# A change to a kernel

A Trainium2 kernel in raw Bass. Each change is traced through the code before it is run; then its result is given, and at the end why.

## The inputs

From the reference program:

~~~python
kernel_name = 'mk_sandwich_d1_jaxref_r8_7fdab2'
_drawn_inputs = setup_inputs
def setup_inputs(seed: int=0):
    np.random.seed(seed)
    _w = jnp.asarray
    def _L0_attn_setup():
        import jax, jax.numpy as jnp
        import numpy as np
        B, T, C, R = (8, 128, 128, 64)
        EPS = 1e-05
        key = jax.random.key(seed)
        ks = jax.random.split(key, 8)
        x = jax.random.normal(ks[0], (B, T, C), dtype=jnp.float32)
        W_attn = jax.random.normal(ks[1], (3 * C, C), dtype=jnp.float32) * 0.02
        W_proj = jax.random.normal(ks[2], (C, C), dtype=jnp.float32) * 0.02
        lora_attn_A = jax.random.normal(ks[3], (C, R), dtype=jnp.float32) * 0.02
        lora_attn_B = jax.random.normal(ks[4], (R, 3 * C), dtype=jnp.float32) * 0.02
        lora_proj_A = jax.random.normal(ks[5], (C, R), dtype=jnp.float32) * 0.02
        lora_proj_B = jax.random.normal(ks[6], (R, C), dtype=jnp.float32) * 0.02
        bn_gamma = jnp.ones((3 * C,), dtype=jnp.float32)
        bn_beta = jnp.zeros((3 * C,), dtype=jnp.float32)
        return {'x': x, 'W_attn': W_attn, 'W_proj': W_proj, 'lora_attn_A': lora_attn_A, 'lora_attn_B': lora_attn_B, 'lora_proj_A': lora_proj_A, 'lora_proj_B': lora_proj_B, 'bn_gamma': bn_gamma, 'bn_beta': bn_beta}
    _L0_attn_in = _L0_attn_setup()
    def _L0_ffn_setup():
        import jax, jax.numpy as jnp
        import numpy as np
        E = 16
        F_C = 2.0
        D = 128
        I = 4 * D
        IS = 2 * D
        B, S = (4, 128)
        key = jax.random.key(seed)
        ks = jax.random.split(key, 8)
        w = 0.02
        return {'hidden_states': jax.random.normal(ks[0], (B, S, D), dtype=jnp.float32), 'gate_w': jax.random.normal(ks[1], (E, D), dtype=jnp.float32) * w, 'Wg': jax.random.normal(ks[2], (E, I, D), dtype=jnp.float32) * w, 'Wu': jax.random.normal(ks[3], (E, I, D), dtype=jnp.float32) * w, 'Wd': jax.random.normal(ks[4], (E, D, I), dtype=jnp.float32) * w, 'Sg': jax.random.normal(ks[5], (IS, D), dtype=jnp.float32) * w, 'Su': jax.random.normal(ks[6], (IS, D), dtype=jnp.float32) * w, 'Sd': jax.random.normal(ks[7], (D, IS), dtype=jnp.float32) * w}
    _L0_ffn_in = _L0_ffn_setup()
    _d = {'L0_attn_x': _L0_attn_in['x'], 'L0_attn_W_attn': _L0_attn_in['W_attn'], 'L0_attn_W_proj': _L0_attn_in['W_proj'], 'L0_attn_lora_attn_A': _L0_attn_in['lora_attn_A'], 'L0_attn_lora_attn_B': _L0_attn_in['lora_attn_B'], 'L0_attn_lora_proj_A': _L0_attn_in['lora_proj_A'], 'L0_attn_lora_proj_B': _L0_attn_in['lora_proj_B'], 'L0_attn_bn_gamma': _L0_attn_in['bn_gamma'], 'L0_attn_bn_beta': _L0_attn_in['bn_beta'], 'L0_ffn_gate_w': _L0_ffn_in['gate_w'], 'L0_ffn_Wg': _L0_ffn_in['Wg'], 'L0_ffn_Wu': _L0_ffn_in['Wu'], 'L0_ffn_Wd': _L0_ffn_in['Wd'], 'L0_ffn_Sg': _L0_ffn_in['Sg'], 'L0_ffn_Su': _L0_ffn_in['Su'], 'L0_ffn_Sd': _L0_ffn_in['Sd']}
    _x0 = _d['L0_attn_x']
    _d['L0_attn_x'] = jax.random.normal(jax.random.fold_in(jax.random.key(seed), 1), (16, 256, 128), dtype=_x0.dtype)
    del _x0
    return _d
def setup_inputs(seed=0):
    import zlib
    import numpy as np
    out = dict(_drawn_inputs(seed))
    spreads = {'L0_attn_bn_gamma': (1.0, 0.2), 'L0_attn_bn_beta': (0.0, 0.1)}
    factors = {}
    for name, (base, spread) in spreads.items():
        noise = np.random.default_rng([zlib.crc32(name.encode()), seed]).standard_normal(out[name].shape)
        drawn = base * np.exp(spread * noise) if base else spread * noise
        out[name] = jnp.asarray(drawn.astype(out[name].dtype))
    for name, factor in factors.items():
        out[name] = (out[name] * factor).astype(out[name].dtype)
    return out
~~~

## The kernel

This version passes the check below. Parts that the changes do not touch are left out, as marked.

~~~python
from contextlib import ExitStack
import concourse.bass as bass
from concourse import mybir
F32 = mybir.dt.float32
BF16 = mybir.dt.bfloat16
F16 = mybir.dt.float16
I32 = mybir.dt.int32
ALU = mybir.AluOpType
ACT = mybir.ActivationFunctionType
AX = mybir.AxisListType.X
P = 128
EPS = 1e-5
MASKED = -1.0e30
ds = bass.ds
def pipeline(eng, body, steps, lo, hi, turn=2):
    for n in range(lo):
        body(n // turn, n % turn)
    with eng.Fori(lo // turn, hi // turn) as h:
        for k in range(turn):
            body(h, k)
    for n in range(hi, steps):
        body(n // turn, n % turn)
def stage(h, k, behind, count, turn=2):
    n = turn * h + k - behind
    if isinstance(n, int) and not 0 <= n < count:
        return None
    return n, h + (k - behind) // turn, (k - behind) % turn
def need(eng, semaphore, value):
    if not isinstance(value, int) or value > 0:
        eng.wait_ge(semaphore, value)
def build(nc, x, low_rank_in, attn_w_in, ffn_w_in, w_experts, out):
    TOK = x.shape[0]
    D = x.shape[1]
    NT = TOK // P
    B = TOK // 256
    R = low_rank_in.shape[0]
    E = w_experts.shape[0]
    CAP = TOK * 2 // E
    NS = CAP // P
    IC = w_experts.shape[2] // (3 * P)
    GU = 2 * IC * P
    SC = (ffn_w_in.shape[1] - E) // (3 * P)
    NG = TOK // 512
    NCH = TOK // P
    ROW = D + E
    DIGITS = 15
    FOUR_BIT = 21
    LEFT = (2 * DIGITS - 2 - FOUR_BIT) // 2 + 1
    UPPER = DIGITS - 8
    SIGNED = 3
    UP64 = 2.0 ** 64
    SCALE = float(D) ** -0.5
    W_UP = 64.0
    XB, OB, AHEAD = 4, 4, 4
    assert D == P and CAP == 512 and E * 8 == P and NCH * E == 512 and NG * 2 == DIGITS + 1
    table = nc.dram_tensor("token_table", [TOK, ROW], F32, kind="Internal").ap()
    SHARES = ((0, 2, 4, 6, 8, 10, 12, 14), (1, 3, 5, 7, 9, 11, 13, 15))
    NPL = len(SHARES)
    planes = [nc.dram_tensor(f"ffn_plane{m}", [TOK, D], F32, kind="Internal").ap() for m in range(NPL)]
    def plane_of(n):
        return [m for m in range(NPL) if n in SHARES[m]][0]
    def opens(n):
        return n == SHARES[plane_of(n)][0]
    def written_before(n):
        share = SHARES[plane_of(n)]
        return share[share.index(n) - 1]
    def closing(m):
        return SHARES[m][-1]
    with ExitStack() as ctx:
        def sb(name, shape, dt=F32):
            return ctx.enter_context(nc.sbuf_tensor(name, shape, dt))
        def sem(name):
            return ctx.enter_context(nc.semaphore(name))
        bank = [ctx.enter_context(nc.psum_tensor(f"bank{i}", [P, 512], F32)) for i in range(8)]
        x_sb = sb("x_sb", [P, NT, D])
        xT = sb("xT", [P, TOK])
        ident = sb("ident", [P, P])
        ident16 = sb("ident16", [P, P], BF16)
        causal = sb("causal", [P, 384], BF16)
        ones16 = sb("ones16", [P, P], F16)
        before = sb("before", [P, P], F16)
# ... lines 82 to 190 left out
        early = sb("early", [P, 4 * SC, 512])
        sgelu, sup = early[:, 0:SC, :], early[:, SC:2 * SC, :]
        shid = early[:, 2 * SC:4 * SC, :].rearrange("p (k c) n -> p k c n", k=2)
        hsum = xn[:, :, :, :].rearrange("p g i d -> p (g i d)")[:, 0:TOK].rearrange("p (t d) -> p t d", d=D)
        arrived = [xT[:, :].rearrange("p (t d) -> p t d", d=D),
                   early[:, :, :].rearrange("p c n -> p (c n)").rearrange("p (t d) -> p t d", d=D)]
# ... lines 197 to 273 left out
        sh_out_copied = sem("sh_out_copied")
        zeros_set = sem("zeros_set")
        zeroed = sem("zeroed")
        plane_loaded = [[sem(f"plane_loaded{i}_{seg}") for seg in range(4)] for i in range(2)]
        plane_added = sem("plane_added")
        place_step = sem("place_step")
        places_ready = sem("places_ready")
# ... lines 281 to 301 left out
        tail_done = sem("tail_done")
        tail_scaled = sem("tail_scaled")
        eo_scaled = sem("eo_scaled")
        scattered = [sem(f"scattered{i}") for i in range(OB)]
        sum_loaded = [sem(f"sum_loaded{i}") for i in range(4)]
        fin_step = sem("fin_step")
        fin_var = sem("fin_var")
        fin_pow = sem("fin_pow")
        fin_shift = sem("fin_shift")
        fin_normed = sem("fin_normed")
        fin_ready_pool = sem("fin_ready_pool")
        fin_ready_dve = sem("fin_ready_dve")
        stored = sem("stored")
        PER_MAX, PER_IDX = 2, 3
        PLACES = 4
        FIRST, PER = 12, 3
        SOFT = ((0, 3 * NT // 4), (3 * NT // 4, NT))
        SOFT_STEP = B + 3
        A_STEPS, A_LO, A_HI = B + 7, 8, B - 2
        def expert(n):
            return n if 0 <= n < E else None
        x_v = x.rearrange("(t q) d -> q t d", q=P)
        out_v = out.rearrange("(t q) d -> q t d", q=P)
        planes_v = [a.rearrange("(q t) d -> q t d", q=P) for a in planes]
        table_v = table.rearrange("(t q) r -> q t r", q=P)
        zeros = hid[:, 0, 0:2, :].rearrange("p c n -> p (c n)")
        LAST = ((0, 4), (4, 12), (12, 20), (20, 28), (28, 32))
        LAST_LOADS = ((0, 4), (4, 12), (12, 20), (20, 32))
        ON_DVE = (1, 5, 9, 13, 15)
        def normed(g, i, width):
            return xn[:, ds(g, 1), i, 0:width].rearrange("p a d -> p (a d)")
        block = ctx.enter_context(nc.Block())
        @block.sync
        def _(sp):
            for g in range(NG):
                if g >= 4:
                    sp.wait_ge(x_loaded[g % 4], 16 * (g // 4))
                sp.dma_start(x_sb[:, 4 * g:4 * g + 4, :], x_v[:, 4 * g:4 * g + 4, :]).then_inc(x_loaded[g % 4], 16)
            for e in range(2):
                sp.dma_start(w_gu[:, e, :], w_experts[e, :, 0:GU]).then_inc(gu_loaded[e], 16)
            for e in range(2):
                sp.dma_start(w_down[:, e, :], w_experts[e, :, GU:]).then_inc(down_loaded[e], 16)
            def load_now(n, k):
                need(sp, vals_done, n - 1)
                sp.dma_start(xT_now[:, k, :], xT[:, ds(256 * n, 256)]).then_inc(xT_now_loaded[k], 16)
            def body(h, k):
                if s := stage(h, k, -1, B):
                    load_now(s[0], s[2])
                if s := stage(h, k, 4, B):
                    n, _, kk = s
                    sp.wait_ge(xr_ready, n + 1)
                    sp.dma_start(table_v[:, ds(2 * n, 2), 0:D], xr[:, kk, :, :]).then_inc(xr_stored[kk], 16)
                if s := stage(h, k, 5, B):
                    n, _, kk = s
                    sp.wait_ge(xrT_ready, n + 1)
                    sp.dma_start(xT[:, ds(256 * n, 256)], xrT[:, kk, :]).then_inc(xrT_kept[kk], 16)
            def zero(m, lo, hi):
                rows = planes[m].rearrange("(q r) d -> q (r d)", q=P).rearrange("q (b n) -> q b n", n=1024)
                sp.dma_start(rows[:, lo:hi, :], zeros.unsqueeze(1).to_broadcast([P, hi - lo, 1024])).then_inc(zeroed, 16)
            sp.wait_ge(xT_ready, NG)
            load_now(0, 0)
            pipeline(sp, body, A_STEPS, A_LO, A_HI)
            for p in range(2):
                sp.wait_ge(soft_dve[p], 5)
            sp.dma_start(table_v[:, :, D:ROW], score[:, :, :]).then_inc(score_stored, 16)
            sp.wait_ge(score_stored, 16)
            sp.dma_start(chunked[:, :, :],
                         table.rearrange("(p j) r -> p j r", j=32)[:, :, D:ROW]).then_inc(chunks_loaded, 16)
            sp.wait_ge(zeros_set, 1)
            for m in range(NPL):
                for b in range(2):
                    zero(m, 2 * b, 2 * b + 2)
            def load_plane(m):
                n, k = closing(m), m % 2
                sp.wait_ge(scattered[n % OB], 16 * NS * (n // OB + 1))
                need(sp, plane_added, 4 * (m - 1))
                for seg in range(4):
                    t = slice(8 * seg, 8 * seg + 8)
                    sp.dma_start(arrived[k][:, t, :], planes_v[m][:, t, :]).then_inc(plane_loaded[k][seg], 16)
            for e in range(2, E + 1):
                if e < E:
                    sp.wait_ge(gu_hi_ready, e - 1)
                    sp.wait_ge(gu_lo_ready, e - 1)
                    sp.dma_start(w_gu[:, e % 2, :], w_experts[e, :, 0:GU]).then_inc(gu_loaded[e % 2], 16)
                if e > 2:
                    sp.wait_ge(eo_done, e - 2)
                    sp.dma_start(w_down[:, (e - 1) % 2, :], w_experts[e - 1, :, GU:]).then_inc(down_loaded[(e - 1) % 2], 16)
                for m in range(NPL - 1):
                    if e == closing(m) + 6:
                        load_plane(m)
            for m in range(NPL - 1):
                if closing(m) + 6 > E:
                    load_plane(m)
            sp.wait_ge(scattered[(E - 1) % OB], 16 * NS * (E // OB))
            sp.wait_ge(plane_added, 4 * (NPL - 2))
            for i, (lo, hi) in enumerate(LAST_LOADS):
                sp.dma_start(arrived[(NPL - 1) % 2][:, lo:hi, :], planes_v[NPL - 1][:, lo:hi, :]).then_inc(sum_loaded[i], 16)
            for g in range(NG):
                on_dve = sum(p < 2 * g + 2 for p in ON_DVE)
                sp.wait_ge(fin_ready_pool, 2 * g + 2 - on_dve)
                need(sp, fin_ready_dve, on_dve)
                sp.dma_start(out_v[:, 4 * g:4 * g + 4, :], x_sb[:, 4 * g:4 * g + 4, :]).then_inc(stored, 16)
            sp.wait_ge(stored, 16 * NG)
        @block.gpsimd
        def _(pool):
            done = [0]
            def step(ins):
                done[0] += 1
                ins.then_inc(consts_step, 1)
                pool.wait_ge(consts_step, done[0])
            def diagonal(tile, value, base, fill_where=ALU.not_equal):
                return nc.gpsimd.affine_select(out=tile, in_=tile, compare_op=fill_where, fill=value, base=base,
                                               pattern=[[-1, tile.shape[-1]]], channel_multiplier=1)
            step(nc.gpsimd.memset(neg_half[:], -0.5))
            step(nc.gpsimd.memset(ident[:], 0.0))
            step(diagonal(ident[:, :], 1.0, 0))
            step(nc.gpsimd.tensor_copy(ident16[:], ident[:]))
            step(nc.gpsimd.memset(causal[:], 0.0))
            for lo in (0, 256):
# ... lines 421 to 424 left out
            def first(h, k):
                if s := stage(h, k, 0, NG):
                    g = s[0]
                    pool.wait_ge(ln1_var, g + 1)
                    need(pool, ln1_done_act, 2 * (g - 1))
                    nc.gpsimd.tensor_tensor(rstd[:, k, :], veps[:, k, :], neg_half[:, 0:4],
                                            ALU.pow).then_inc(ln1_rstd, 1)
# ... lines 432 to 463 left out
            def body(h, k):
# ... lines 465 to 472 left out
                if s := stage(h, k, 4, B):
# ... lines 474 to 477 left out
                    nc.gpsimd.tensor_tensor(xr[:, kk, :, :], x_sb[:, ds(2 * n, 2), :],
                                            mv2[:, 1 - kk, :, 0:1].to_broadcast([P, 2, D]),
                                            ALU.subtract).then_inc(xr_less_mean, 1)
                    pool.wait_ge(xr_less_mean, n + 1)
                    pool.wait_ge(norm_pow, n + 2)
                    nc.gpsimd.tensor_tensor(xr[:, kk, :, :], xr[:, kk, :, :],
                                            rstd2[:, 1 - kk, 2:4].unsqueeze(2).to_broadcast([P, 2, D]),
                                            ALU.mult).then_inc(xr_ready, 1)
                if s := stage(h, k, 2, B + 2):
# ... lines 487 to 508 left out
            def gather(n):
                k = n % XB
                pool.wait_ge(idx_step, PER_IDX * (n + 1))
                if n >= XB:
                    pool.wait_ge(xg_turned, n - XB + 1)
                    pool.wait_ge(kept, n - XB + 1)
                pool.sem_inc(pool_waited, 1)
                for t in range(NS):
                    nc.gpsimd.indirect_dma_start(
                        out=xg[:, k, t, :], out_offset=None, in_=table[:, :],
                        in_offset=bass.IndirectOffsetOnAxis(ap=idx[:, n, t:t + 1], axis=0)).then_inc(gathered[k], 16)
            def scatter(n):
                k = n % OB
                if n == 0:
                    pool.wait_ge(zeroed, 32 * NPL)
                if n % PLACES == 0:
                    pool.wait_ge(places_ready, n // PLACES + 1)
# ... lines 526 to 531 left out
                for t in range(NS):
                    if n == E - 1:
                        pool.wait_ge(tail_scaled, t + 1)
                    nc.gpsimd.indirect_dma_start(
                        out=planes[plane_of(n)][:, :],
                        out_offset=bass.IndirectOffsetOnAxis(ap=place[:, n, t:t + 1], axis=0),
                        in_=eo[:, k, t, :], in_offset=None,
                        compute_op=ALU.bypass if opens(n) else ALU.add).then_inc(scattered[k], 16)
            for b in range(2):
                pool.wait_ge(xr_stored[b], 16 * (B // 2))
# ... lines 542 to 548 left out
            def last_pow(n):
                lo, hi = LAST[n]
                pool.wait_ge(fin_var, n + 1)
                nc.gpsimd.tensor_tensor(fin_rstd[:, lo:hi], fin_veps[:, lo:hi], neg_half[:, 0:hi - lo],
                                        ALU.pow).then_inc(fin_pow, 1)
            def last_adds(n):
                lo, hi = LAST[n]
                for p in range(lo // 2, hi // 2):
                    if p not in ON_DVE:
                        pool.wait_ge(fin_normed, 2 * p + 2)
                        t = slice(2 * p, 2 * p + 2)
                        nc.gpsimd.tensor_tensor(x_sb[:, t, :], x_sb[:, t, :], hsum[:, t, :],
                                                ALU.add).then_inc(fin_ready_pool, 1)
# ... lines 562 to 567 left out
        def _(pe):
            pe.wait_ge(consts_ready, 1)
            def prepare(part):
                if part == 0:
                    pe.wait_ge(attn_loaded, 16 * 2)
                    nc.tensor.matmul(bank[3][:, 0:384], ident[:, :], wa[:, :], start=True, stop=False)
                    nc.tensor.matmul(bank[3][:, 0:384], aat[:, :], ab[:, :], start=False, stop=True).then_inc(prep_pe, 1)
                    nc.tensor.matmul(bank[4][:, 0:D], ident[:, :], wp[:, :], start=True, stop=False)
                    nc.tensor.matmul(bank[4][:, 0:D], pat[:, :], pb[:, :], start=False, stop=True).then_inc(prep_pe, 1)
                elif part == 1:
                    pe.wait_ge(prep_act, 2)
# ... lines 579 to 581 left out
                    last.then_inc(prep_pe, 1)
                    nc.tensor.transpose(bank[6][:, 0:P], wmp[:, :], ident[:, :]).then_inc(prep_pe, 1)
                else:
                    pe.wait_ge(prep_act, 4)
# ... lines 586 to 630 left out
            def body(h, k):
                s0, s1, s2 = stage(h, k, 0, B), stage(h, k, 1, B), stage(h, k, 2, B)
                if s0:
# ... lines 634 to 639 left out
                    nc.tensor.matmul(sp_bank[:, P:384], zT[:, kk, P:256], xT[:, ds(256 * n, 256)],
                                     start=False, stop=True).then_inc(scores_done, 1)
                if s2:
                    n, _, kk = s2
# ... lines 644 to 649 left out
                    nc.tensor.matmul(bank[5 + kk][:, P:256], probsT[:, kk, 256:384], vals[:, kk, P:256],
                                     start=False, stop=True).then_inc(f_done, 1)
                if s1:
                    n, _, kk = s1
# ... lines 654 to 694 left out
            def turn_queries(n):
                need(pe, z_copied, n)
                need(pe, xrT_ready, n - 6)
                nc.tensor.matmul(bank[0][:, 0:256], mix[:, :], xT[:, ds(256 * n, 256)],
                                 start=True, stop=True).then_inc(z_done, 1)
# ... lines 700 to 712 left out
            def out_half(g, a):
                if a == 0:
                    pe.wait_ge(sh_hid, SC * (g + 1))
                    need(pe, sh_out_copied, g)
                for j in range(2 * a, 2 * a + 2):
                    for c in range(SC):
                        last = nc.tensor.matmul(bank[5][:, j * D:(j + 1) * D],
                                                shid[:, g % 2, c, j * P:(j + 1) * P], sd[:, c, :],
                                                start=c == 0, stop=c == SC - 1)
                if a == 1:
                    last.then_inc(sh_out_done, 1)
            def sum_counts(i):
                pe.wait_ge(counted, i + 1)
                if i >= SIGNED:
                    pe.wait_ge(counted_act, i - SIGNED + 1)
                nc.tensor.matmul(bank[6][:, 0:7], same_expert[:, :], count[:, :],
                                 start=True, stop=True).then_inc(counts_summed, 1)
            def shared(g):
                for c in range(SC):
                    if SC * g + c == DIGITS:
                        pe.wait_ge(rank_dve, 1)
                        nc.tensor.transpose(bank[0][:, 0:E], least_wide[0:E, :], ident[0:E, 0:E]).then_inc(rank_pe, 1)
                    if g < NG:
                        cols = slice(512 * g, 512 * g + 512)
# ... lines 737 to 753 left out
            pe.wait_ge(rank_dve, 11)
            base_wide = chunk_base[:, :].unsqueeze(2).to_broadcast([P, E, 32])
            for i, a in enumerate((above_sum[:, :, :], equal_taken[:, :, :], base_wide)):
                last = nc.tensor.matmul(bank[0][:, :].rearrange("p (e j) -> p e j", j=32), differ[:, :], a,
# ... lines 758 to 764 left out
            def look_up(n):
                pe.wait_ge(started_ready, n + 1)
                if n >= 1:
                    pe.wait_ge(idx_step, PER_IDX * n)
                for t in range(NS):
                    last = nc.tensor.matmul(bank[0][:, t * 33:t * 33 + 33], started[:, n % 2, t * P:(t + 1) * P],
                                            rank_steps[:, n, :], start=True, stop=True)
                last.then_inc(looked_up, 1)
            def turn_tokens(n):
                k = n % XB
                pe.wait_ge(gathered[k], 16 * NS * (n // XB + 1))
                if n >= 1:
                    pe.wait_ge(xgT_lo_ready, n)
                for t in range(NS):
                    last = nc.tensor.transpose(bank[1][:, t * P:(t + 1) * P], xg[:, k, t, 0:D], ident[:, :])
                last.then_inc(xg_turned, 1)
            def product(dst, k, c):
                cols = slice(c * P, (c + 1) * P)
                nc.tensor.matmul(dst, w_gu_hi[:, k, cols], xgT_hi[:, k, :], start=True, stop=False)
                nc.tensor.matmul(dst, w_gu_hi[:, k, cols], xgT_lo[:, k, :], start=False, stop=False)
                return nc.tensor.matmul(dst, w_gu_lo[:, k, cols], xgT_hi[:, k, :], start=False, stop=True)
            def gate_up(n, c):
                if c == 0:
                    pe.wait_ge(gu_lo_ready, n + 1)
                    pe.wait_ge(gu_hi_ready, n + 1)
                    pe.wait_ge(xgT_hi_ready, n + 1)
                    pe.wait_ge(xgT_lo_ready, n + 1)
                need(pe, gelu_done, IC * n + c - 1)
                product(bank[2 + c % 2][:, :], n % 2, c).then_inc(gate_done, 1)
                need(pe, hid_done, IC * n + c - 1)
                product(bank[4 + c % 2][:, :], n % 2, IC + c).then_inc(up_done, 1)
            def down(n):
# ... lines 797 to 801 left out
                for t in range(NS):
                    made = bank[2 + t][:, 0:D] if tail else bank[6 + k][:, t * D:(t + 1) * D]
                    for c in range(IC):
                        last = nc.tensor.matmul(made, hid[:, k, c, t * P:(t + 1) * P],
# ... lines 806 to 816 left out
                    gate_up(n, 0)
                if n >= 1:
                    down(n - 1)
                if n < E:
                    gate_up(n, 1)
                if n + 1 < E:
                    turn_tokens(n + 1)
                if n < E:
                    gate_up(n, 2)
                if n + AHEAD + 1 < E:
                    look_up(n + AHEAD + 1)
                if n < E:
                    gate_up(n, 3)
            pe.wait_ge(eo_scaled, E - 1)
            pe.wait_ge(tail_scaled, NS)
            def sum_before(b):
                if b % 2 == 0:
                    pe.wait_ge(plane_added, 4 * (NPL - 2) + b // 2 + 1)
                nc.tensor.matmul(bank[b][:, :], ident[:, :], hsum[:, 4 * b:4 * b + 4, :], start=True, stop=False)
            for b in range(4):
                sum_before(b)
            for i, (lo, hi) in enumerate(LAST_LOADS):
                pe.wait_ge(sum_loaded[i], 16)
                for b in range(lo // 4, hi // 4):
                    nc.tensor.matmul(bank[b][:, :], ident[:, :], arrived[(NPL - 1) % 2][:, 4 * b:4 * b + 4, :],
                                     start=False, stop=True).then_inc(summed, 1)
                    if b + 4 < 8:
                        sum_before(b + 4)
        @block.scalar
        def _(act):
            act.dma_start(low_rank[:, :], low_rank_in).then_inc(attn_loaded, 16)
            act.dma_start(attn_w[:, :], attn_w_in).then_inc(attn_loaded, 16)
            act.dma_start(ffn_w[:, :], ffn_w_in).then_inc(ffn_loaded, 16)
            def prepare(part):
                if part == 0:
                    act.wait_ge(prep_pe, 2)
                    nc.scalar.activation(wm_raw[:, :], bank[3][:, 0:384], ACT.Copy).then_inc(prep_act, 1)
                    nc.scalar.activation(wmp[:, :], bank[4][:, 0:D], ACT.Copy).then_inc(prep_act, 1)
                elif part == 1:
                    act.wait_ge(prep_pe, 4)
                    nc.scalar.activation(wmT[:, :].rearrange("p (r k) -> p k r", k=3),
                                         bank[5][:, 0:384].rearrange("p (k r) -> p k r", k=3),
                                         ACT.Copy).then_inc(prep_act, 1)
                    nc.scalar.activation(wmpT[:, :], bank[6][:, 0:P], ACT.Copy).then_inc(prep_act, 1)
                else:
                    act.wait_ge(prep_pe, 6)
                    nc.scalar.activation(wn[:, :, :], bank[3][:, 0:384].rearrange("p (k r) -> p k r", k=3),
# ... lines 864 to 917 left out
            def soft_exponents(p):
                act.wait_ge(soft_dve[p], 2)
                lo, hi = SOFT[p]
                nc.scalar.activation(logit[:, lo:hi, :], logit[:, lo:hi, :], ACT.Exp).then_inc(soft_exp[p], 1)
            def copy_queries(n, k):
                act.wait_ge(z_done, n + 1)
                need(act, scores_done, n - 1)
                nc.scalar.activation(zT[:, k, :], bank[0][:, 0:256], ACT.Identity,
                                     bias=mix_bias[:, 0:1]).then_inc(z_copied, 1)
# ... lines 927 to 932 left out
            def count_signs(i):
                k = i % 2
                act.wait_ge(search_step, FIRST + PER * i)
                nc.scalar.activation(below[:, :], cand[:, k, 3:4].bitcast(F32), ACT.Copy, scale=UP64).then_inc(below_ready, 1)
                act.wait_ge(below_ready, i - SIGNED + 1)
                nc.scalar.activation(signs[:, :], by_expert[:, :], ACT.Sign, bias=below[:, 0:1],
                                     scale=UP64 * (1.0 - 2.0 ** -24), accum_out=count[:, 2:3]).then_inc(counted_act, 1)
            def shared(g):
# ... lines 941 to 949 left out
                if g >= 1:
                    act.wait_ge(sh_out_done, g)
                    nc.scalar.activation(hsum[:, 4 * (g - 1):4 * g, :], bank[5][:, :].rearrange("p (j d) -> p j d", d=D),
                                         ACT.Copy).then_inc(sh_out_copied, 1)
            for g in range(NG):
                shared(g)
            def weights_hi(n):
                k = n % 2
                act.wait_ge(gu_loaded[k], 16 * (n // 2 + 1))
                need(act, up_done, IC * (n - 1))
                nc.scalar.activation(w_gu_hi[:, k, :], w_gu[:, k, :], ACT.Copy, scale=W_UP).then_inc(gu_hi_ready, 1)
            def tokens_hi(n):
                act.wait_ge(xg_turned, n + 1)
                need(act, up_done, IC * (n - 1))
                nc.scalar.activation(xgT_hi[:, n % 2, :], bank[1][:, :], ACT.Copy).then_inc(xgT_hi_ready, 1)
            def gelus(n, c):
                act.wait_ge(gate_done, IC * n + c + 1)
                need(act, hid_done, IC * n + c - 1)
                nc.scalar.activation(gelu[:, c % 2, :], bank[2 + c % 2][:, :], ACT.Gelu,
                                     scale=1.0 / W_UP).then_inc(gelu_done, 1)
# ... lines 970 to 990 left out
        def _(dve):
            nc.vector.memset(xn[:, :, :, D:D + 1], 1.0).then_inc(ln1_step, 1)
            nc.vector.memset(stat2[:, :, :, :], 1.0).then_inc(ln1_step, 1)
            nc.vector.memset(zeros, 0.0).then_inc(zeros_set, 1)
            LN1 = 8
            def stats(h, j, k):
# ... lines 997 to 1012 left out
            def shift_and_norm(g, k, i):
                if i == 0:
                    dve.wait_ge(ln1_rstd, g + 1)
                    need(dve, ln1_done_act, 2 * (g - 1))
                    nc.vector.scalar_tensor_tensor(out=shiftm[:, k, :], in0=mv[:, k, :, 0], scalar=-1.0,
                                                   in1=rstd[:, k, :], op0=ALU.mult, op1=ALU.mult).then_inc(ln1_shift, 1)
                nc.vector.tensor_scalar(normed(g, i, D), x_sb[:, ds(4 * g + i, 1), :].rearrange("p a d -> p (a d)"),
                                        mv[:, k, i, 0:1], rstd[:, k, i:i + 1], ALU.subtract,
                                        ALU.mult).then_inc(ln1_done, 1)
# ... lines 1022 to 1056 left out
            dve.wait_ge(fold_dve, 12)
            nc.vector.tensor_copy(bv_wide[:, :], bn[:, 7, 2:3].to_broadcast([P, P])).then_inc(fold_dve, 1)
            dve.wait_ge(fold_pe, 4)
            nc.vector.tensor_scalar(mix[:, :], bank[3][:, 0:D], -SCALE, None, ALU.mult).then_inc(fold_dve, 1)
# ... lines 1061 to 1110 left out
            def soft_less_max(p):
                lo, hi = SOFT[p]
                dve.wait_ge(logits_done, hi // 2)
                lg = bank[(7, 1)[p]][:, 0:(hi - lo) * E].rearrange("p (t e) -> p t e", e=E)
                nc.vector.tensor_reduce(rmax[:, lo:hi], lg, AX, ALU.max).then_inc(soft_dve[p], 1)
                dve.wait_ge(soft_dve[p], 1)
                nc.vector.tensor_tensor(logit[:, lo:hi, :], lg, rmax[:, lo:hi].unsqueeze(2).to_broadcast([P, hi - lo, E]),
                                        ALU.subtract).then_inc(soft_dve[p], 1)
            def soft_divide(p):
                lo, hi = SOFT[p]
                dve.wait_ge(soft_exp[p], 1)
                nc.vector.tensor_reduce(rsum[:, lo:hi], logit[:, lo:hi, :], AX, ALU.add).then_inc(soft_dve[p], 1)
                dve.wait_ge(soft_dve[p], 3)
                nc.vector.reciprocal(rinv[:, lo:hi], rsum[:, lo:hi]).then_inc(soft_dve[p], 1)
                dve.wait_ge(soft_dve[p], 4)
                nc.vector.tensor_tensor(score[:, lo:hi, :], logit[:, lo:hi, :],
                                        rinv[:, lo:hi].unsqueeze(2).to_broadcast([P, hi - lo, E]),
                                        ALU.mult).then_inc(soft_dve[p], 1)
# ... lines 1129 to 1185 left out
            def ranks():
                nc.vector.tensor_copy(least_wide[0:E, :],
                                      cand[0:E, 1, 0:1].bitcast(F32).to_broadcast([E, P])).then_inc(rank_dve, 1)
                dve.wait_ge(rank_pe, 1)
                nc.vector.tensor_copy(least[:, :], bank[0][:, 0:E]).then_inc(rank_dve, 1)
                dve.wait_ge(rank_dve, 2)
                dve.wait_ge(chunks_loaded, 16)
                ch = chunked[:, :, :].rearrange("p j e -> p e j")
                lw = least[:, :].unsqueeze(2).to_broadcast([P, E, 32])
                nc.vector.tensor_tensor(above[:, :, :], ch, lw, ALU.is_gt).then_inc(rank_dve, 1)
                nc.vector.tensor_tensor(equal[:, :, :], ch, lw, ALU.is_equal).then_inc(rank_dve, 1)
                def flat(a):
                    return a[:, :, :].rearrange("p e j -> p (e j)")
                for i, (src, dst) in enumerate(((above, above_sum), (equal, equal_sum))):
                    dve.wait_ge(rank_dve, 3 + i)
# ... lines 1201 to 1212 left out
                nc.vector.tensor_tensor(equal_taken[:, :, :], equal_sum[:, :, :],
                                        wanted_here[:, :].unsqueeze(2).to_broadcast([P, E, 32]),
                                        ALU.min).then_inc(rank_dve, 1)
                dve.wait_ge(rank_pe, 4)
# ... lines 1217 to 1219 left out
            def start_slots(n):
                if n >= 2:
                    dve.wait_ge(looked_up, n - 1)
                nc.vector.tensor_scalar(started[:, n % 2, :], slot_row[:, :], first_rank[:, n:n + 1], None,
                                        ALU.is_ge).then_inc(started_ready, 1)
            def index(n):
                dve.wait_ge(looked_up, n + 1)
                lk = bank[0][:, 0:NS * 33].rearrange("p (t j) -> p t j", j=33)
                nc.vector.tensor_tensor(passed[:, :, :], lk[:, :, 0:32], slot_col[:, :, :], ALU.is_le).then_inc(idx_step, 1)
                dve.wait_ge(idx_step, PER_IDX * n + 1)
                nc.vector.tensor_reduce(passed_sum[:, :], passed[:, :, :], AX, ALU.add).then_inc(idx_step, 1)
                dve.wait_ge(idx_step, PER_IDX * n + 2)
                nc.vector.scalar_tensor_tensor(out=idx[:, n, :], in0=lk[:, :, 32], scalar=32.0, in1=passed_sum[:, :],
                                               op0=ALU.mult, op1=ALU.add).then_inc(idx_step, 1)
            def places(b):
                of = slice(PLACES * b, PLACES * (b + 1))
                dve.wait_ge(idx_step, PER_IDX * PLACES * (b + 1))
                nc.vector.tensor_scalar(low_part[:, of, :], idx[:, of, :], P - 1, 5, ALU.bitwise_and,
                                        ALU.logical_shift_left).then_inc(place_step, 1)
                dve.wait_ge(place_step, b + 1)
                nc.vector.scalar_tensor_tensor(out=place[:, of, :], in0=idx[:, of, :], scalar=7, in1=low_part[:, of, :],
                                               op0=ALU.logical_shift_right, op1=ALU.bitwise_or).then_inc(places_ready, 1)
            def add_plane(m, seg):
                t = slice(8 * seg, 8 * seg + 8)
                dve.wait_ge(plane_loaded[m % 2][seg], 16 * (m // 2 + 1))
                if m >= 1:
                    dve.wait_ge(plane_added, 4 * (m - 1) + seg + 1)
                nc.vector.tensor_tensor(hsum[:, t, :], hsum[:, t, :], arrived[m % 2][:, t, :],
                                        ALU.add).then_inc(plane_added, 1)
            def keep_scores(n):
                dve.wait_ge(gathered[n % XB], 16 * NS * (n // XB + 1))
                nc.vector.tensor_scalar(weight[:, n, :].unsqueeze(2), xg[:, n % XB, :, D + n:D + n + 1], 1.0 / W_UP, None,
                                        ALU.mult).then_inc(kept, 1)
            def weights_lo(n):
                k = n % 2
                dve.wait_ge(gu_hi_ready, n + 1)
                need(dve, up_done, IC * (n - 1))
                nc.vector.scalar_tensor_tensor(out=w_gu_lo[:, k, :], in0=w_gu[:, k, :], scalar=W_UP,
                                               in1=w_gu_hi[:, k, :], op0=ALU.mult,
                                               op1=ALU.subtract).then_inc(gu_lo_ready, 1)
            def tokens_lo(n):
                k = n % 2
                dve.wait_ge(xgT_hi_ready, n + 1)
                need(dve, up_done, IC * (n - 1))
                nc.vector.tensor_tensor(xgT_lo[:, k, :], bank[1][:, :], xgT_hi[:, k, :],
                                        ALU.subtract).then_inc(xgT_lo_ready, 1)
            def scale_out(n):
# ... lines 1267 to 1270 left out
                if n == E - 1:
                    for t in range(NS):
                        dve.wait_ge(tail_done, t + 1)
                        nc.vector.tensor_scalar(eo[:, k, t, :], bank[2 + t][:, 0:D],
                                                weight[:, n, t:t + 1], None, ALU.mult).then_inc(tail_scaled, 1)
                    return
                dve.wait_ge(eo_done, n + 1)
                nc.vector.tensor_tensor(eo[:, k, :, :], bank[6 + n % 2][:, :].rearrange("p (t d) -> p t d", d=D),
                                        weight[:, n, :].unsqueeze(2).to_broadcast([P, NS, D]),
                                        ALU.mult).then_inc(eo_scaled, 1)
            def hidden(n, c):
                if c == 0:
                    need(dve, eo_done, n - 1)
                dve.wait_ge(gelu_done, IC * n + c + 1)
                dve.wait_ge(up_done, IC * n + c + 1)
                nc.vector.tensor_tensor(hid[:, n % 2, c, :], gelu[:, c % 2, :], bank[4 + c % 2][:, :],
                                        ALU.mult).then_inc(hid_done, 1)
            for n in range(2):
                start_slots(n)
            for n in range(AHEAD + 1):
                index(n)
                if n + 2 < AHEAD + 1:
                    start_slots(n + 2)
            places(0)
            weights_lo(0)
            tokens_lo(0)
            keep_scores(0)
            ADD_AFTER = 6
            ADDS = {}
            for m in range(NPL - 1):
                if closing(m) + ADD_AFTER <= E:
                    for seg in range(4):
                        ADDS.setdefault(closing(m) + ADD_AFTER + seg // 2, []).append((m, seg))
            dve.wait_ge(zeroed, 32 * NPL)
            dve.wait_ge(sh_out_copied, NG)
            for n in range(E + 1):
                later = n + AHEAD + 1
                adds = ADDS.get(n, ())
                if n < E:
                    hidden(n, 0)
                if later < E:
                    start_slots(later)
                if n + 1 < E:
                    weights_lo(n + 1)
                if n >= 1:
                    scale_out(n - 1)
                if n < E:
                    hidden(n, 1)
                if n + 1 < E:
                    tokens_lo(n + 1)
                    keep_scores(n + 1)
                if n < E:
                    hidden(n, 2)
                for m, seg in adds[:len(adds) // 2]:
                    add_plane(m, seg)
                if n < E:
                    hidden(n, 3)
                if later < E:
                    index(later)
                    if later % PLACES == PLACES - 1:
                        places(later // PLACES)
                for m, seg in adds[len(adds) // 2:]:
                    add_plane(m, seg)
            for m in range(NPL - 1):
                if closing(m) + ADD_AFTER > E:
                    for seg in range(4):
                        add_plane(m, seg)
            SMALL = 4
            def last_stats(lo, hi):
                for i in range(lo, hi):
                    if i % 4 == 0:
                        dve.wait_ge(summed, i // 4 + 1)
                    nc.vector.bn_stats(fin_stat[:, i, :], bank[i // 4][:, i % 4 * D:i % 4 * D + D]).then_inc(fin_step, 1)
            def last_var(n):
                lo, hi = LAST[n]
                made = hi + SMALL * n
                dve.wait_ge(fin_step, made)
                nc.vector.tensor_tensor(fin_sums[:, lo:hi, :], fin_stat[:, lo:hi, 1:3], fin_stat[:, lo:hi, 4:6],
                                        ALU.add).then_inc(fin_step, 1)
                nc.vector.tensor_tensor(fin_gap[:, lo:hi], fin_stat[:, lo:hi, 1], fin_stat[:, lo:hi, 4],
# ... lines 1351 to 1360 left out
            def last_shift(n):
                lo, hi = LAST[n]
                dve.wait_ge(fin_pow, n + 1)
                nc.vector.scalar_tensor_tensor(out=fin_less[:, lo:hi], in0=fin_sums[:, lo:hi, 0], scalar=-0.5,
                                               in1=fin_rstd[:, lo:hi], op0=ALU.mult, op1=ALU.mult).then_inc(fin_shift, 1)
            def last_add(n):
                lo, hi = LAST[n]
                for p in ON_DVE:
                    if lo <= 2 * p < hi:
                        dve.wait_ge(fin_normed, 2 * p + 2)
                        t = slice(2 * p, 2 * p + 2)
                        nc.vector.tensor_tensor(x_sb[:, t, :], x_sb[:, t, :], hsum[:, t, :],
                                                ALU.add).then_inc(fin_ready_dve, 1)
            last_stats(*LAST[0])
# ... lines 1375 to 1386 left out
def kernel(**inputs):
# ... lines 1388 to 1405 left out
    arrays = {k: np.ascontiguousarray(v) for k, v in arrays.items()}
    nc = bacc.Bacc("TRN2", target_bir_lowering=False, num_devices=1)
    args = {k: nc.dram_tensor(f"in_{k}", v.shape, mybir.dt.from_np(v.dtype), kind="ExternalInput").ap()
            for k, v in arrays.items()}
    out = nc.dram_tensor("out", (x.shape[0] * x.shape[1], d), F32, kind="ExternalOutput").ap()
    build(nc, *args.values(), out)
    r = run_bass_kernel_spmd(nc, [{f"in_{k}": v for k, v in arrays.items()}], core_ids=[0])
    return r.results[0]["out"].reshape(x.shape)
~~~

## The check

Each version is built for the chip and then run in the instruction-level simulator with its race detector on. The run must end, and the outputs must be finite and agree with the reference within bounds. A version can fail by a data race, a semaphore race, a deadlock, NaN or inf, wrong values, a read of memory that it has not written, or a refusal by the build. The simulator fills memory that was never written with NaN and refuses most reads of bytes that still belong to an earlier tile.

## Change 1, to the kernel above

~~~diff
--- before.py
+++ after.py
@@ -54,7 +54,7 @@
     XB, OB, AHEAD = 4, 4, 4
     assert D == P and CAP == 512 and E * 8 == P and NCH * E == 512 and NG * 2 == DIGITS + 1
     table = nc.dram_tensor("token_table", [TOK, ROW], F32, kind="Internal").ap()
-    SHARES = ((0, 2, 4, 6, 8, 10, 12, 14), (1, 3, 5, 7, 9, 11, 13, 15))
+    SHARES = ((0, 1), (2, 3), (4, 5), (6, 7), (8, 9), (10,), (11,), (12,), (13,), (14,), (15,))
     NPL = len(SHARES)
     planes = [nc.dram_tensor(f"ffn_plane{m}", [TOK, D], F32, kind="Internal").ap() for m in range(NPL)]
     def plane_of(n):
@@ -314,6 +314,10 @@
         stored = sem("stored")
         PER_MAX, PER_IDX = 2, 3
         PLACES = 4
+        EARLY_ZEROS = 2
+        ON_VECTOR = NPL - 2
+        def added_at(m):
+            return closing(m) + 5
         FIRST, PER = 12, 3
         SOFT = ((0, 3 * NT // 4), (3 * NT // 4, NT))
         SOFT_STEP = B + 3
@@ -341,6 +345,13 @@
                 sp.dma_start(w_gu[:, e, :], w_experts[e, :, 0:GU]).then_inc(gu_loaded[e], 16)
             for e in range(2):
                 sp.dma_start(w_down[:, e, :], w_experts[e, :, GU:]).then_inc(down_loaded[e], 16)
+            def zero(m, lo, hi):
+                rows = planes[m].rearrange("(q r) d -> q (r d)", q=P).rearrange("q (b n) -> q b n", n=1024)
+                sp.dma_start(rows[:, lo:hi, :], zeros.unsqueeze(1).to_broadcast([P, hi - lo, 1024])).then_inc(zeroed, 16)
+            sp.wait_ge(zeros_set, 1)
+            for m in range(EARLY_ZEROS):
+                for b in range(2):
+                    zero(m, 2 * b, 2 * b + 2)
             def load_now(n, k):
                 need(sp, vals_done, n - 1)
                 sp.dma_start(xT_now[:, k, :], xT[:, ds(256 * n, 256)]).then_inc(xT_now_loaded[k], 16)
@@ -355,9 +366,6 @@
                     n, _, kk = s
                     sp.wait_ge(xrT_ready, n + 1)
                     sp.dma_start(xT[:, ds(256 * n, 256)], xrT[:, kk, :]).then_inc(xrT_kept[kk], 16)
-            def zero(m, lo, hi):
-                rows = planes[m].rearrange("(q r) d -> q (r d)", q=P).rearrange("q (b n) -> q b n", n=1024)
-                sp.dma_start(rows[:, lo:hi, :], zeros.unsqueeze(1).to_broadcast([P, hi - lo, 1024])).then_inc(zeroed, 16)
             sp.wait_ge(xT_ready, NG)
             load_now(0, 0)
             pipeline(sp, body, A_STEPS, A_LO, A_HI)
@@ -367,8 +375,7 @@
             sp.wait_ge(score_stored, 16)
             sp.dma_start(chunked[:, :, :],
                          table.rearrange("(p j) r -> p j r", j=32)[:, :, D:ROW]).then_inc(chunks_loaded, 16)
-            sp.wait_ge(zeros_set, 1)
-            for m in range(NPL):
+            for m in range(EARLY_ZEROS, NPL):
                 for b in range(2):
                     zero(m, 2 * b, 2 * b + 2)
             def load_plane(m):
@@ -387,10 +394,10 @@
                     sp.wait_ge(eo_done, e - 2)
                     sp.dma_start(w_down[:, (e - 1) % 2, :], w_experts[e - 1, :, GU:]).then_inc(down_loaded[(e - 1) % 2], 16)
                 for m in range(NPL - 1):
-                    if e == closing(m) + 6:
+                    if e == added_at(m):
                         load_plane(m)
             for m in range(NPL - 1):
-                if closing(m) + 6 > E:
+                if added_at(m) > E:
                     load_plane(m)
             sp.wait_ge(scattered[(E - 1) % OB], 16 * NS * (E // OB))
             sp.wait_ge(plane_added, 4 * (NPL - 2))
@@ -829,19 +836,20 @@
                     gate_up(n, 3)
             pe.wait_ge(eo_scaled, E - 1)
             pe.wait_ge(tail_scaled, NS)
-            def sum_before(b):
+            for b in range(8):
                 if b % 2 == 0:
-                    pe.wait_ge(plane_added, 4 * (NPL - 2) + b // 2 + 1)
-                nc.tensor.matmul(bank[b][:, :], ident[:, :], hsum[:, 4 * b:4 * b + 4, :], start=True, stop=False)
-            for b in range(4):
-                sum_before(b)
+                    pe.wait_ge(plane_loaded[ON_VECTOR % 2][b // 2], 16 * (ON_VECTOR // 2 + 1))
+                nc.tensor.matmul(bank[b][:, :], ident[:, :], arrived[ON_VECTOR % 2][:, 4 * b:4 * b + 4, :],
+                                 start=True, stop=False)
+            for b in range(8):
+                if b % 2 == 0:
+                    pe.wait_ge(plane_added, 4 * (ON_VECTOR - 1) + b // 2 + 1)
+                nc.tensor.matmul(bank[b][:, :], ident[:, :], hsum[:, 4 * b:4 * b + 4, :], start=False, stop=False)
             for i, (lo, hi) in enumerate(LAST_LOADS):
                 pe.wait_ge(sum_loaded[i], 16)
                 for b in range(lo // 4, hi // 4):
                     nc.tensor.matmul(bank[b][:, :], ident[:, :], arrived[(NPL - 1) % 2][:, 4 * b:4 * b + 4, :],
                                      start=False, stop=True).then_inc(summed, 1)
-                    if b + 4 < 8:
-                        sum_before(b + 4)
         @block.scalar
         def _(act):
             act.dma_start(low_rank[:, :], low_rank_in).then_inc(attn_loaded, 16)
@@ -1295,12 +1303,11 @@
             weights_lo(0)
             tokens_lo(0)
             keep_scores(0)
-            ADD_AFTER = 6
             ADDS = {}
-            for m in range(NPL - 1):
-                if closing(m) + ADD_AFTER <= E:
+            for m in range(ON_VECTOR):
+                if added_at(m) < E:
                     for seg in range(4):
-                        ADDS.setdefault(closing(m) + ADD_AFTER + seg // 2, []).append((m, seg))
+                        ADDS.setdefault(added_at(m) + seg // 2, []).append((m, seg))
             dve.wait_ge(zeroed, 32 * NPL)
             dve.wait_ge(sh_out_copied, NG)
             for n in range(E + 1):
@@ -1331,8 +1338,8 @@
                         places(later // PLACES)
                 for m, seg in adds[len(adds) // 2:]:
                     add_plane(m, seg)
-            for m in range(NPL - 1):
-                if closing(m) + ADD_AFTER > E:
+            for m in range(ON_VECTOR):
+                if added_at(m) >= E:
                     for seg in range(4):
                         add_plane(m, seg)
             SMALL = 4
~~~

### Trace

1. The hunks, in order.
- `SHARES` becomes 11 groups, so `NPL` goes from 2 to 11: five pairs, then experts 10 to 15 alone. There are 11 DRAM planes.
- New names `EARLY_ZEROS = 2`, `ON_VECTOR = NPL - 2` = 9, `added_at(m) = closing(m) + 5`.
- `zero` moves up on sync. Planes 0 and 1 are zeroed before the attention phase, planes 2 to 10 at the old place. Semaphores `zeros_set` and `zeroed`.
- `load_plane` is issued at `e == added_at(m)`, or after the loop if that exceeds `E`. It writes `arrived[0]` (`xT`) and `arrived[1]` (`early`).
- The tensor tail puts three terms in each of banks 0 to 7: plane 9, `hsum`, plane 10.
- The vector engine adds planes 0 to 8 only, some inside the expert loop.

2. Zero counts. Does `zeroed` still reach its waits? `zero` is called twice per plane with +16 each: 4 early calls give 64, 18 later ones give 288, total 352. Both waits use `32 * NPL` = 352, the exact total, so no partial count can satisfy them. Each plane has 4096 values per partition, four blocks of 1024, and the calls cover 0:2 and 2:4. Every byte that a plane load reads is therefore initialised.

3. Early zeros. Is the source written before sync reads it? `nc.vector.memset(zeros, 0.0).then_inc(zeros_set, 1)` is the third vector instruction, with no wait before it, and `sp.wait_ge(zeros_set, 1)` guards the read. The source is in `hid`. The first `hidden` follows `dve.wait_ge(zeroed, 32 * NPL)`, so no expert overwrites it while it is read. The wait cannot stall sync for ever, since those memsets depend on nothing.

4. Scatter grouping. Expert 0 opens plane 0 with bypass and expert 1 adds; expert 10 opens plane 5 alone. A pair's add must follow the first scatter. That wait belongs in the left-out part of `scatter`, and `written_before` is defined for it; with pairs it names expert n-1. For an opener `written_before` would wrap to the last of the share, as it would have for expert 0 formerly, so the call has to be guarded already. The Trainium skill's DMA page asks for a completion wait between an accumulating DMA and an earlier write of the same bytes. Whether it stands here is not visible, but grouping only changes its arguments.

5. Load schedule by hand. Closings are 1, 3, 5, 7, 9, 10, 11, 12, 13, 14, 15. `added_at` for planes 0 to 9 is 6, 8, 10, 12, 14, 15, 16, 17, 18, 19. In the sync loop, `e` runs 2 to 16, so planes 0 to 6 load inside. `added_at(m) > E` takes 7, 8, 9 afterwards. Each plane 0 to 9 is loaded once, and plane 10 by `LAST_LOADS`.

6. Add schedule. `added_at(m) < E` takes planes 0 to 5: segments at n = 6,6,7,7; 8,8,9,9; 10,10,11,11; 12,12,13,13; 14,14,15,15; 15,15,16,16. `ADDS[15]` is (4,2),(4,3),(5,0),(5,1), in order, and `ADDS[16]` is (5,2),(5,3). The vector loop reaches n = 16. After it come planes 6, 7, 8. The different comparisons (`>` against `>=`) put plane 6 in the sync loop and in the vector tail: loaded once, added once. The total is 36 increments of `plane_added`.

7. Slot reuse. Can a load overwrite a slot still read? Plane 2 needs `plane_added` 4, hence plane 0 added. Plane 8 needs 28, so plane 6 is done. Plane 9 needs 32, so plane 7 is done. Plane 10 goes to `arrived[0]` after `plane_added, 4 * (NPL - 2)` = 36, so plane 8 is done. `plane_loaded[k][seg]` is raised for plane m+2 only after plane m's adds passed their wait, so 16*(m//2+1) has one meaning. Plane 9 ends at 16*5 = 80, the value the tensor engine awaits.

8. Overwriting `xT` and `early` in mid-run is new. Do earlier readers finish? Plane 0 waits `scattered[1]` at 64. That scatter carries `eo` from `scale_out(1)`, which follows `eo_done` from `down(1)`, which follows the shared-expert matmuls in tensor order. `out_half`'s reads of `shid` precede it too. Scalar's copies of `hsum` are awaited by `dve.wait_ge(sh_out_copied, NG)` before any add. Whether another view of `xT` or `early` lives into the expert loop lies in the left-out allocations; none appears in the printed expert code.

9. Deadlock. Sync at e = 6 waits `gu_hi_ready` 5, `gu_lo_ready` 5, `eo_done` 4 and scatter 1 before plane 0; the vector engine wants that at n = 6. `weights_lo(4)` ran at n = 3, `down(3)` runs in tensor trip 4, and `scale_out(1)` ran at n = 2. Middle trip e = 12: expert 7's scatter, with `scale_out(7)` at n = 8 and `places(1)` at n = 2; `plane_added` 8 was reached at n = 9.
Last trips: e = 15 needs scatter 10 and 16 adds, reached at n = 13. Then e = 16 issues expert 15's `w_down` before plane 6, whose 20 adds come at n = 15. Sync always needs events earlier than the vector trip that waits on it. The gpsimd order of gather and scatter is partly left out; `gather(n)` needs only `kept` n-3 and index n, both earlier. No cycle appears.

10. Tail waits. Plane 7 needs 24 adds, plane 8 needs 28, plane 9 needs 32 and scatter 14. The vector engine reaches these adds after `scale_out(15)`, which depends on no tail load. Plane 10 waits `scattered[3]` at 256, which is expert 15.

11. Tensor tail. Are all eight banks free at once? `pe.wait_ge(eo_scaled, E - 1)` covers banks 6 and 7; `tail_scaled` 4 covers 2 to 5. Bank 0's last `index` and bank 1's `tokens_lo` precede in vector order; scalar's read of bank 1 was awaited at `xgT_hi_ready`. Banks 2 and 3's gelu reads precede the `hidden` results.
Each bank takes one `start=True` whole-bank matmul, two with `start=False`. The Trainium skill on PSUM says `first_mm` clears only its own bank, so eight open groups do not disturb each other. Each output is 512 fp32, one bank.

12. Tail values. `plane_added, 4 * (ON_VECTOR - 1) + b // 2 + 1` gives 33 to 36: plane 8's segments, 8 blocks each, matching two banks of 4 blocks. `hsum` thus holds shared output plus planes 0 to 8; plane 9 and plane 10 are added once each. `LAST_LOADS` yields banks 0; 1,2; 3,4; 5,6,7, so `summed` rises in the order that `last_stats` expects. All `hsum` reads now precede the first `summed`, so a later overwrite of `hsum` is safer than before.

13. Weighing. No fault follows from the printed lines. The riskiest new access is the mid-loop load into `xT` and `early`, closed by `sp.wait_ge(scattered[n % OB], ...)` with `need(sp, plane_added, 4 * (m - 1))`. The remaining doubt is a hidden alias of these buffers or the hidden scatter wait. The forecast is a pass.

Verdict before the run: it passes the check (chance of passing: 86 in 100).

### Result

The version passed the check. It also gave the right result on a Trainium2 chip.

## Why change 1 passed

A near version failed with a data race:

~~~text
RaceCondition: Single-core race (core 0)
READ(early) without proper synchronization with prior op WRITE(early) that updates plane_loaded1_2 to 64, but this READ only waited on plane_loaded1_2 >= 48. The prior op is SDMA packets on HWDGE queue of SP (qSPDynamicHW) engines 0,1,2,3,4,5,6,7,8,9,10,11,12,13,14,15 (#142 on engine 0).
Prior Instruction I-338 :  SP DMACopy out=[dt.float32@early_set+2048:[[4096, 128], [1, 1024]]] in=[dt.float32@ffn_plane7_set+2048:[[4096, 128], [1, 1024]]] queue=qSPDynamicHW mode=Copy oob_is_err=True cce_op=AluOpType.bypass single_packet=False ant_dge_precooked=True  update:S[plane_loaded1_2]+=16
[cut]
~~~

From that version to this one:

~~~diff
--- before.py
+++ after.py
@@ -318,5 +318,5 @@
         ON_VECTOR = NPL - 2
         def added_at(m):
-            return closing(m) + (5 if closing(m) < 11 else 4)
+            return closing(m) + 5
         FIRST, PER = 12, 3
         SOFT = ((0, 3 * NT // 4), (3 * NT // 4, NT))
~~~

The break that the near version shows is a plane load overwriting half of `early` that is not yet added. `load_plane` guards it with `need(sp, plane_added, 4 * (m - 1))`, a bare count. By the code, that count means planes 0 to m-2 are done only if adds are issued plane by plane. `return closing(m) + 5` keeps them so: planes 4 and 5 start at trips 14 and 15, giving `(4,2),(4,3),(5,0),(5,1)` at 15 and `(5,2),(5,3)` at 16. Plane 6 starts at 16, fails `added_at(m) < E`, and is added after the loop. At count 24, plane 5 is therefore whole.

In the near version `closing(m) + (5 if closing(m) < 11 else 4)` gives planes 5 and 6 the same trip, 15. Trip 15 then issues `(4,2),(4,3),(5,0),(5,1),(6,0),(6,1)`, and the count reaches 24 with `(5,2),(5,3)` still to come. That releases plane 7's load into `early`. The message names the write from `ffn_plane7` at offset 2048, which is 16 blocks of 128, segment 2, raising `plane_loaded1_2` to 64. The read that waited for 48 is `add_plane(5, 2)`, since 16 * (5 // 2 + 1) = 48 and no other printed wait on `plane_loaded1_2` asks for 48; the message as printed does not name it. The rule that this pair is unordered comes from the message and the code.

The trace in hindsight. Steps 6 and 7 decided it: step 6 lists trip 15's adds "in order", and step 7 turns the counts into finished planes. Step 7 does not state that its counts depend on that order, which is what the near version broke.

Step 9 is false in "`gather(n)` needs only `kept` n-3 and index n": it also has `pool.wait_ge(xg_turned, n - XB + 1)`, which is likewise n-3. Step 12 is false in "All `hsum` reads now precede the first `summed`": the matmul reads do, but `last_adds` and `last_add` read `hsum` later.

Steps 4, 8 and 9 left the scatter wait, aliases and Pool order open on left-out lines. The pass settles them for the simulator's run, and the separate chip run gave the right result.

To carry over. When a buffer's reuse is released by a count of additions, list the additions in issue order for each loop trip after any schedule change, and check that two groups starting in one trip do not interleave before the count is taken to mean that one group is finished.
